# A change to a kernel

A Trainium2 kernel in raw Bass. Each change is traced through the code before it is run; then its result is given, and at the end why.

## The inputs

From the reference program:

~~~python
kernel_name = 'mk_decoder_preln_d1_seqx_r8_5ca915'
~~~

The reference program's inputs, by name, type and shape:

~~~text
x: float32 [8, 256, 128]
ctx_1024: float32 [8, 256, 128]
L0_attn_latent_queries: float32 [1, 64, 16, 8]
L0_attn_W_k: float32 [128, 128]
L0_attn_W_v: float32 [128, 128]
L0_attn_W_g: float32 [1024, 128]
L0_attn_W_p: float32 [128, 128]
L0_xattn_igate_kernel: float32 [384, 4]
L0_xattn_igate_bias: float32 [4]
L0_xattn_fgate_kernel: float32 [384, 4]
L0_xattn_fgate_bias: float32 [4]
L0_xattn_rms_scale: float32 [32]
L0_ffn_gate_w: float32 [8, 128]
L0_ffn_we_gate: float32 [8, 128, 128]
L0_ffn_we_up: float32 [8, 128, 128]
L0_ffn_we_down: float32 [8, 128, 128]
L0_ffn_ws_gate: float32 [256, 128]
L0_ffn_ws_up: float32 [256, 128]
L0_ffn_ws_down: float32 [128, 256]
~~~

## The kernel

This version passes the check below. Parts that the changes do not touch are left out, as marked.

~~~python
from contextlib import ExitStack
import numpy as np
import concourse.bass as bass
from concourse import mybir
ALU = mybir.AluOpType
ACT = mybir.ActivationFunctionType
AX_X = mybir.AxisListType.X
F32 = mybir.dt.float32
BF16 = mybir.dt.bfloat16
U32 = mybir.dt.uint32
B, T, C = 8, 256, 128
P = 128
TT = T // P
NT = B * TT
H, L, D = 16, 64, 8
HP = H // 2
NH, HD = 4, 32
BH = B * NH
E, I = 8, 128
NSH = 2
CAP = 640
BLK = 4
NB = NT // BLK
WV = 2 * D + 1
VCOLS = (HP - 1) * TT * WV + P
# ... lines 26 to 33 stand in the diff
    inv = (np.float32(1.0) / np.float32(10000.0) ** (np.arange(0, D, 2, dtype=np.float32) / np.float32(D))).astype(np.float32)
    ang = pos[None, :] * inv[(np.arange(C) % D) // 2][:, None]
    sign = np.where(np.arange(C) % 2 == 0, -1.0, 1.0).astype(np.float32)[:, None]
    latent = np.where(np.arange(L)[None, :] <= (np.arange(P) % L)[:, None], 0.0, NEG)
    i = np.arange(P)
    return {
        "ident": np.eye(P, dtype=np.float32),
        "rope_cos": np.cos(ang).astype(np.float32),
        "rope_sin": (np.sin(ang) * sign).astype(np.float32),
        "latent_mask": np.tile(latent, (1, 8)).astype(np.float32),
# ... lines 44 to 47 left out
class Chain:
    def __init__(self, eng, sem):
        self.eng, self.sem, self.total, self.base, self.k = eng, sem, 0, 0, 0
    def loop(self, t, per):
        self.total += self.k
        self.base, self.per, self.k = self.total + t * per, per, 0
# ... lines 54 to 57 left out
    def count(self, ins):
        self.k += 1
        ins.then_inc(self.sem, 1)
    def wait(self):
        self.eng.wait_ge(self.sem, self.base + self.k)
    def step(self, ins):
        self.count(ins)
        self.wait()
def decoder_layer(nc, a, out):
    scale = 1.0 / float(np.sqrt(D))
    qk_scale = 1.0 / float(np.sqrt(HD))
    with ExitStack() as ctx:
        def sb(name, shape, dt=F32):
            return ctx.enter_context(nc.sbuf_tensor(name, shape, dt))
        def pb(name, shape):
            return ctx.enter_context(nc.psum_tensor(name, shape, F32))
        def sem(name):
            return ctx.enter_context(nc.semaphore(name))
# ... lines 76 to 78 left out
        ctxT = sb("ctxT_s", [C, B * T])
        wk, wkr, wv, wp = (sb(n, [C, C]) for n in ("wk", "wkr", "wv", "wp"))
        wg = sb("wg", [C, H * L])
        qblk = sb("qblk_s", [C, HP, P])
        we_g, we_u, we_d = (sb(n, [P, E + NSH, P]) for n in ("we_g_s", "we_u_s", "we_d_s"))
        gate_w = sb("gate_w_s", [C, 96])
        kq, kk, kv = (sb(n, [C, B, 2 * BH]) for n in ("kq_s", "kk_s", "kv_s"))
        gate_bias = sb("gate_bias_s", [2 * BH, 1])
        rms = sb("rms_s", [P, TT, C])
        ident, ident_b = sb("ident_s", [P, P]), sb("ident_b", [P, P], BF16)
        cos, sin = sb("cos", [C, P]), sb("sin", [C, P])
        latent_mask, latent_mask_b = sb("latent_mask_s", [P, 512]), sb("latent_mask_b", [P, 512], BF16)
        causal, causal_b = sb("causal_s", [P, P]), sb("causal_b", [P, P], BF16)
        before, before_b = sb("before_s", [P, P]), sb("before_b", [P, P], BF16)
# ... lines 93 to 103 stand in the diff
        vaug = sb("vaug", [P, VCOLS])
        s_max, s_sub, prob, pT = sb("s_max", [P, 16]), sb("s_sub", [P, 1024]), sb("prob", [P, 1024]), sb("pT", [P, 1024])
        g_max, g_sub, g_exp = sb("g_max", [P, TT, H]), sb("g_sub", [P, TT, 1024]), sb("g_exp", [P, TT, 1024])
        eT = sb("eT", [P, HP, T])
        a_rden, a_n0, a_n1 = sb("a_rden", [P, HP, TT]), sb("a_n0", [P, HP, D]), sb("a_n1", [P, HP, D])
        lat = sb("lat", [P, HP, 32])
        wu, wnT = sb("wu", [P, 2, T]), sb("wnT", [C, T])
        w_rden, wn = sb("w_rden", [P, NH * HP]), sb("wn", [P, TT, C])
        krow, gr = sb("krow", [2 * BH, T]), sb("gr", [2 * BH, T])
# ... lines 113 to 127 left out
        top8, idx8, idxf = sb("top8", [P, NT, 8]), sb("idx8", [P, NT, 8], U32), sb("idxf", [P, 2, NT])
        wsum, wrec, w2 = sb("wsum", [P, NT]), sb("wrec", [P, NT]), sb("w2", [P, 2, NT])
        oh0, oh1, ohb = sb("oh0", [P, E, NT]), sb("oh1", [P, E, NT]), sb("ohb", [P, E, NT], BF16)
        carry, tot, pre, pos = (sb(n, [P, E, NT]) for n in ("carry", "tot", "pre", "pos"))
        ow0, ow1, ow, comb = (sb(n, [P, E, NT]) for n in ("ow0", "ow1", "ow", "comb"))
        act_warm = sb("act_warm", [P, 1])
        si = [sb(f"si{i}", [P, BLK * P]) for i in range(2)]
        hh = [sb(f"hh{i}", [P, BLK * P]) for i in range(2)]
        yw = [sb(f"yw{i}", [P, BLK, C]) for i in range(2)]
# ... lines 137 to 143 stand in the diff
        dve_own, act_own, pool_own = sem("dve_own"), sem("act_own"), sem("pool_own")
        krow_mm, krow_a = sem("krow_mm"), sem("krow_a")
        kv_mm, g_mm, s_mm, pt_mm, at_mm, et_mm = (sem(n) for n in ("kv_mm", "g_mm", "s_mm", "pt_mm", "at_mm", "et_mm"))
        wt_mm, wtr_mm, wn_mm, pr_mm, xn_mm, q_mm = (sem(n) for n in ("wt_mm", "wtr_mm", "wn_mm", "pr_mm", "xn_mm", "q_mm"))
# ... lines 148 to 157 stand in the diff
        lg_mm, lsub_v, lexp_a, ohb_v, cnt_mm, comb_v = (sem(n) for n in ("lg_mm", "lsub_v", "lexp_a", "ohb_v", "cnt_mm", "comb_v"))
        gu_mm, si_a, hh_v, dn_mm, yw_v, acc_p, fin_v = (sem(n) for n in ("gu_mm", "si_a", "hh_v", "dn_mm", "yw_v", "acc_p", "fin_v"))
        block = ctx.enter_context(nc.Block())
        x_dram = a["x"].rearrange("b (n p) d -> p (b n) d", p=P)
# ... lines 162 to 168 stand in the diff
        toks = lambda b: bass.ds(b * T, T)
# ... lines 170 to 180 stand in the diff
                sp.dma_start(dst[:], a[src]).then_inc(exp_ld, 16)
            def load_kv(b, par):
                for h in range(NH):
                    rows = slice(HD * h, HD * h + HD)
                    sp.dma_start(kTm[par][rows, h, :], a["ctxT"][rows, toks(b)]).then_inc(kv_ld[par], 16)
                sp.dma_start(vv[par][:], ctx_dram[b]).then_inc(kv_ld[par], 16)
            sp.wait_ge(const_p, 2)
            load_kv(0, 0)
            load_kv(1, 1)
            with sp.Fori(0, B // 2 - 1) as i:
                for par in range(2):
                    sp.wait_ge(pv_mm, 2 * i + par + 1)
                    load_kv(2 * i + par + 2, par)
            with sp.Fori(0, NB) as k:
                sp.wait_ge(fin_v, k + 1)
                sp.dma_start(out_dram[:, bass.ds(k * BLK, BLK), :], x[:, bass.ds(k * BLK, BLK), :]).then_inc(out_st, 16)
            sp.wait_ge(out_st, 16 * NB)
        @block.gpsimd
# ... lines 199 to 204 stand in the diff
            pool.memset(kTm[1][:], 0.0).then_inc(const_p, 1)
# ... lines 206 to 239 stand in the diff
            def sum_experts(k, first):
                for e in range(1, E):
                    pool.wait_ge(yw_v, k * E + e + 1)
                    if e > 1:
                        pool.wait_ge(acc_p, k * (E - 1) + e - 1)
                    elif not first:
                        pool.wait_ge(fin_v, k)
                    pool.tensor_tensor(acc[:], acc[:] if e > 1 else yw[0][:], yw[e % 2][:], ALU.add).then_inc(acc_p, 1)
            sum_experts(0, True)
            with pool.Fori(1, NB) as k:
                sum_experts(k, False)
# ... lines 251 to 259 stand in the diff
                    act.wait_ge(et_mm, 2 * b + n - 1)
                act.activation(g_exp[:, n, :], g_sub[:, n, :], ACT.Exp, scale=scale).then_inc(ge_a, 1)
            def copy_xnT(b):
# ... lines 263 to 288 stand in the diff
                if front:
                    act.wait_ge(pt_mm, t + 1)
# ... lines 291 to 307 stand in the diff
            own.step(act.activation(f_abs[f, :], gr[f, :], ACT.Abs))
            own.step(act.activation(f_exp[f, :], f_abs[f, :], ACT.Exp, scale=-1.0))
            act.activation(f_log[f, :], f_exp[f, :], ACT.Ln, bias=1.0).then_inc(flog_a, 1)
            act.wait_ge(m_v, 1)
            act.activation(em[:], m_row[:], ACT.Exp, scale=-1.0).then_inc(em_a, 1)
            act.wait_ge(rowT_v, 1)
            def mix_step(t, front=True, mid=True, tail=True):
                def decays(h):
                    act.wait_ge(d_mm, 4 * t + h + 1)
                    if mid or h >= 2:
                        act.wait_ge(c_v, 4 * t + h - 1)
                    d = halves(ps0, h)
                    g0 = rowT[:, 0, 0, bass.ds(t * NH + h, 1)]
                    g1 = rowT[:, 0, 1, bass.ds(t * NH + h, 1)]
                    act.activation(decay[:, h % 2, 0:T], d[:, 0:T], ACT.Exp, bias=g0).then_inc(d_a, 1)
                    act.activation(decay[:, h % 2, T:T + P], d[:, T:T + P], ACT.Exp, bias=g1).then_inc(d_a, 1)
                if front:
                    decays(0)
                    decays(1)
                if mid:
                    act.wait_ge(pv_mm, t)
                    if tail:
                        act.wait_ge(ht_mm, t - 1)
                    act.copy(hs[:], ps2[:, 0:T])
                    act.copy(ss[:], ps2[:, 512:512 + T]).then_inc(hs_a, 1)
                if front:
                    decays(2)
                if mid:
                    act.wait_ge(ht_mm, t)
# ... lines 337 to 342 stand in the diff
                    act.wait_ge(x3_mm, t - 1)
# ... lines 344 to 350 stand in the diff
            act.wait_ge(lsub_v, 1)
            act.activation(lexp[:], lsub[:], ACT.Exp).then_inc(lexp_a, 1)
            act.wait_ge(lexp_a, 1)
            act.activation(act_warm[:], lexp[:, 0, 0:1], ACT.Silu)
            def silus(k, first):
                for j in range(E + NSH):
                    n = k * (E + NSH) + j
                    act.wait_ge(gu_mm, n + 1)
                    if not first or j >= 2:
                        act.wait_ge(hh_v, n - 1)
                    act.activation(si[j % 2][:], halves(ps0, j), ACT.Silu).then_inc(si_a, 1)
# ... lines 362 to 365 left out
        def _(dve):
            own = Chain(dve, dve_own)
            tt = dve.tensor_tensor
            def stats(b, bn):
                for n in range(TT):
                    own.count(dve.bn_stats(bn[:, n, :], x[:, b * TT + n, :]))
            def moments(bn, mv, done):
                for n in range(TT):
                    ins = dve.bn_aggr(mv[:, n, :], bn[:, n, :])
# ... lines 375 to 388 stand in the diff
            own.step(dve.memset(lat[:], 0.0))
            for h2 in range(2):
                own.step(dve.memset(lat[64 * h2:64 * h2 + 64, :, 2 * D + h2:2 * D + h2 + 1], 1.0))
            own.step(dve.memset(vaug[:], 0.0))
            va = vaug[:, 0:HP * TT * WV].rearrange("q (p n j) -> q p n j", p=HP, n=TT)
            for n in range(TT):
                own.step(dve.memset(va[64 * n:64 * n + 64, :, n, 2 * D:WV], 1.0))
            own.step(dve.memset(zeros[:], 0.0))
            own.step(dve.memset(ones_f[:], 1.0))
# ... lines 398 to 416 stand in the diff
                    dve.wait_ge(used, used_count)
                v = ps[:].rearrange("p (g l) -> p g l", g=n_groups)
                own.step(dve.tensor_reduce(mx, v, AX_X, ALU.max))
                tt(dst.rearrange("p (g l) -> p g l", g=n_groups), v, mx.unsqueeze(2).to_broadcast([P, n_groups, L]),
                   ALU.subtract).then_inc(done, 1)
            def step(t, front=True, nxt=True, tail=True):
                first = not tail
                if nxt:
                    stats(t + 1, bn1)
                if front:
                    dve.wait_ge(kv_mm, t + 1)
                    if not first:
# ... lines 429 to 451 stand in the diff
                    own.step(dve.reciprocal(w_rden[:].rearrange("p (g h) -> p g h", h=2), w[:, :, 2 * D:2 * D + 2]))
                    tt(wn[:].rearrange("p n (g h d) -> p (n g) h d", h=2, d=D),
                       w[:, :, 0:2 * D].rearrange("p g (h d) -> p g h d", h=2),
                       w_rden[:].rearrange("p (g h) -> p g h", h=2).unsqueeze(3).to_broadcast([P, TT * HP, 2, D]),
                       ALU.mult).then_inc(wn_v, 1)
                if front:
                    subtract_max(ps2, H, g_max[:, 1, :], g_sub[:, 1, :], g_mm, 2 * t + 2,
                                 None if first else ge_a, 2 * t, gsub_v)
                if tail:
                    dve.wait_ge(pr_mm, t)
                    tt(x[:, tiles(t - 1), :], x[:, tiles(t - 1), :], ps4[:, 0:T].rearrange("p (n c) -> p n c", n=TT),
# ... lines 463 to 468 stand in the diff
                if front:
                    dve.wait_ge(at_mm, t + 1)
                    av = ps1[:].rearrange("q (p w) -> q p w", p=HP)
                    den = av[:, :, 0:TT * WV].rearrange("q p (n j) -> q p n j", n=TT)[:, :, :, 2 * D]
                    own.step(dve.reciprocal(a_rden[:], den))
                    for h2 in range(2):
                        r = slice(64 * h2, 64 * h2 + 64)
                        for n, dst in enumerate((a_n0, a_n1)):
# ... lines 477 to 482 stand in the diff
                                stats(t - 1, bn2)
                    if tail:
                        moments(bn2, mv2, var2_v)
# ... lines 486 to 499 stand in the diff
            dve.wait_ge(gates_mm, 1)
            dve.wait_ge(krow_a, 1)
            tt(gr[:], ps3[0:2 * BH, 0:T], krow[:], ALU.add).then_inc(gr_v, 1)
            dve.wait_ge(gr_v, 1)
            own.step(dve.tensor_scalar(f_min[f, :], gr[f, :], 0.0, None, ALU.min))
            dve.wait_ge(flog_a, 1)
            own.step(tt(logf[:], f_min[f, :], f_log[f, :], ALU.subtract))
            own.step(dve.tensor_tensor_scan(cs[:], logf[:], zeros[:], 0.0, ALU.add, ALU.add))
            tt(gi[:], gr[0:BH, :], cs[:], ALU.subtract).then_inc(gi_v, 1)
            dve.wait_ge(gi_v, 1)
            own.step(dve.tensor_tensor_scan(top[:], gi[:], gi[:], -3.0e38, ALU.max, ALU.max))
            tt(m_row[:], cs[:], top[:], ALU.add).then_inc(m_v, 1)
# ... lines 512 to 518 left out
            dve.tensor_copy(neg3[2 * BH:3 * BH, :], neg_r2[:]).then_inc(neg3_v, 1)
            dve.wait_ge(rowT_mm, 1)
            dve.tensor_copy(rowT[:].rearrange("p a n r -> p (a n r)"), ps4[:, 0:4 * BH]).then_inc(rowT_v, 1)
            dve.wait_ge(rowT_v, 1)
            def mix_step(t, par, front=True, mid=True, tail=True):
                def weigh(h):
# ... lines 525 to 528 left out
                    dve.scalar_tensor_tensor(out=cc[par][:, h, :], in0=halves(ps1, h)[:, 0:384], scalar=qk_scale,
                                             in1=decay[:, h % 2, :], op0=ALU.mult, op1=ALU.mult).then_inc(c_v, 1)
                if tail:
                    dve.wait_ge(y2_p, t - 1)
                    tt(x[:, tiles(t - 2), :], x[:, tiles(t - 2), :], y2[:], ALU.add).then_inc(x2_v, 1)
                    dve.wait_ge(x2_v, t - 1)
                if front:
                    weigh(0)
# ... lines 537 to 542 stand in the diff
                    moments(bn3, mv3, var3_v)
                if front:
                    weigh(2)
                if mid:
                    dve.wait_ge(ht_mm, t)
                    sums = ps3[:, 0:T].rearrange("p (n h d) -> p n h d", n=TT, h=NH)[:, :, :, 0]
                    tt(n4[:], sums, rowT[:, 1, :, bass.ds((t - 1) * NH, NH)], ALU.max).then_inc(n4_v, 1)
                    dve.wait_ge(n4_v, t)
                    own.step(dve.tensor_scalar(n4e[:], n4[:], RMS_EPS, None, ALU.add))
# ... lines 552 to 555 left out
                    dve.scalar_tensor_tensor(out=v4[:], in0=s4[:], scalar=1.0 / HD, in1=r4s[:],
                                             op0=ALU.mult, op1=ALU.mult).then_inc(var4_v, 1)
                if front:
                    weigh(3)
                if mid:
                    dve.wait_ge(rs4_p, t)
                    own.step(tt(f4[:], r4[:], rs4[:], ALU.mult))
                    if tail:
                        dve.wait_ge(y2_p, t - 1)
# ... lines 565 to 576 stand in the diff
            mix_step(2, 0)
            with dve.Fori(1, B // 2 - 0 - 1) as i:
                own.loop(i - 1, 2 * MIX_DVE_STEPS)
                mix_step(2 * i + 1, 1)
                mix_step(2 * i + 2, 0)
            own.end(B // 2 - 2)
            mix_step(B - 1, 1)
            mix_step(B, 0, front=False)
            mix_step(B + 1, 1, front=False, mid=False)
# ... lines 586 to 589 left out
            tt(lsub[:], lg, bc(lmax[:]), ALU.subtract).then_inc(lsub_v, 1)
# ... lines 591 to 597 left out
            dve.wait_ge(exp_ld, 16 * len(exp_loads))
# ... lines 599 to 609 left out
            tt(ohb[:], oh0[:], oh1[:], ALU.add).then_inc(ohb_v, 1)
# ... lines 611 to 616 left out
            dve.scalar_tensor_tensor(out=comb[:], in0=pos[:], scalar=float(CAP), in1=ow[:],
                                     op0=ALU.is_lt, op1=ALU.mult).then_inc(comb_v, 1)
            dve.wait_ge(comb_v, 1)
            def experts(k, first):
                def hidden(j):
# ... lines 622 to 625 left out
                    tt(hh[j % 2][:], halves(ps1, j), si[j % 2][:], ALU.mult).then_inc(hh_v, 1)
                def weighted(e):
# ... lines 628 to 630 left out
                    tt(yw[e % 2][:], halves(ps2, e).rearrange("p (n c) -> p n c", n=BLK),
                       comb[:, e, bass.ds(k * BLK, BLK)].unsqueeze(2).to_broadcast([P, BLK, C]), ALU.mult).then_inc(yw_v, 1)
# ... lines 633 to 638 left out
                own.step(tt(fin[:], xb, ps3[:].rearrange("p (n c) -> p n c", n=BLK), ALU.add))
                dve.wait_ge(acc_p, (k + 1) * (E - 1))
                tt(xb, fin[:], acc[:], ALU.add).then_inc(fin_v, 1)
            experts(0, True)
            with dve.Fori(1, NB) as k:
                own.loop(k - 1, 1)
                experts(k, False)
            own.end(NB - 1)
# ... lines 647 to 667 stand in the diff
                    if not first:
                        pe.wait_ge(eT_a, 2 * t - 1 + n)
                    for j in range(2):
                        ins = mm(ps[:, 512 * j:512 * j + 512], xnT[:, n * P:(n + 1) * P], wg[:, 512 * j:512 * j + 512],
                                 start=True, stop=True)
                    ins.then_inc(g_mm, 1)
                if front:
                    pe.wait_ge(xnT_a, t + 1)
                    mm(ps3[:, 0:P], wk[:], xkT[:], start=True, stop=True)
                    mm(ps3[:, P:2 * P], wkr[:], xkT[:], start=True, stop=True)
                    mm(ps3[:, 2 * P:3 * P], xkT[:], wv[:], start=True, stop=True).then_inc(kv_mm, 1)
                    gates(0, ps0)
                if tail:
                    pe.wait_ge(eT_a, 2 * t)
                    pe.wait_ge(lat_v, t)
                    if q:
                        pe.wait_ge(x1_v, t - 1)
                    for p in range(HP):
                        r = 32 * (p % 4)
                        ins = mm(ps4[r:r + 32, T * (p // 4):T * (p // 4) + T], lat[:, p, :], eT[:, p, :],
                                 start=True, stop=True)
# ... lines 689 to 694 stand in the diff
                        bank = ps1[:, 512 * half:512 * half + 512]
                        mm(bank, ident_b[:], latent_mask_b[:], start=True, stop=True)
                        for j in range(4):
                            ins = mm(bank[:, P * j:P * j + P], qblk[:, 4 * half + j, :], kT[:], start=False, stop=True,
# ... lines 699 to 738 stand in the diff
                        ins = pe.transpose(ps[:, p * P:(p + 1) * P], g_exp[:, n, p * P:(p + 1) * P], ident[:])
# ... lines 740 to 751 stand in the diff
            with pe.Fori(2, B - 1) as t:
# ... lines 753 to 758 stand in the diff
                ins = mm(ps3[0:2 * BH, 0:T], kq[:, b, :], qT[:, b * T:(b + 1) * T], start=(b == 0), stop=(b == B - 1))
            ins.then_inc(gates_mm, 1)
            pe.wait_ge(gi_v, 1)
            pe.wait_ge(em_a, 1)
            for i, src in enumerate((gi, em)):
                for n in range(TT):
                    o = (TT * i + n) * BH
                    ins = pe.transpose(ps4[:, o:o + BH], src[:, n * P:(n + 1) * P], ident[0:BH, 0:BH])
            ins.then_inc(rowT_mm, 1)
            pe.wait_ge(neg3_v, 1)
            pe.wait_ge(rowT_v, 1)
            def mix_step(t, par, front=True, mid=True, tail=True):
                def scores(h):
# ... lines 772 to 778 left out
                    mm(d[:, T:T + P], ident_b[:], causal_b[:], start=False, stop=True, skip_group_check=True).then_inc(d_mm, 1)
# ... lines 780 to 784 left out
                if front:
                    pe.wait_ge(kv_ld[par], KV_LOADS * 16 * ((t - par) // 2 + 1) if isinstance(t, int) else kv_count[0])
                    scores(0)
                    scores(1)
                if mid:
                    pe.wait_ge(c_v, 4 * t)
                    if tail:
                        pe.wait_ge(x3_a, t - 2) if x3_guard(t) else None
# ... lines 793 to 805 left out
                if mid:
# ... lines 807 to 810 left out
                    for src, ps in ((hs, ps4), (ss, ps3)):
                        for n in range(TT):
                            ins = pe.transpose(ps[:, n * P:(n + 1) * P], src[:, n * P:(n + 1) * P], ident[:])
                    ins.then_inc(ht_mm, 1)
# ... lines 815 to 821 stand in the diff
                        pe.wait_ge(x3_a, t - 2)
                    for n in range(TT):
                        ins = pe.transpose(ps2[:, n * P:(n + 1) * P], xn3[:, n, :], ident[:])
                    ins.then_inc(x3_mm, 1)
            x3_guard = lambda t: not isinstance(t, int) or t > 2
            kv_count = [0]
            mix_step(0, 0, mid=False, tail=False)
            mix_step(1, 1, tail=False)
# ... lines 830 to 838 left out
            pe.wait_ge(exp_ld, 16 * len(exp_loads))
# ... lines 840 to 848 left out
            mm(ps3[:, P:2 * P], ones_b[:], ohf, start=True, stop=True).then_inc(cnt_mm, 1)
            def experts(k, first):
                def up(j):
# ... lines 852 to 857 left out
                    mm(halves(ps1, j), we_u[:, e, :], cols, start=True, stop=True).then_inc(gu_mm, 1)
                def down(j):
# ... lines 860 to 862 left out
                    if j == 0:
                        pe.wait_ge(comb_v, 1) if first else pe.wait_ge(fin_v, k)
                    if not shared and (not first or j - NSH >= 2):
                        pe.wait_ge(yw_v, k * E + j - NSH - 1)
                    ps = ps3[:] if shared else halves(ps2, j)
# ... lines 868 to 880 left out
def kernel(x, ctx_1024, L0_attn_latent_queries, L0_attn_W_k, L0_attn_W_v, L0_attn_W_g, L0_attn_W_p,
# ... lines 882 to 888 left out
    qblk = np.zeros((H, D, HP, 2, L), np.float32)
# ... lines 890 to 906 left out
    arrays = {
# ... lines 908 to 912 left out
        "gate_bias": con(np.concatenate([np.tile(L0_xattn_igate_bias, B), np.tile(L0_xattn_fgate_bias, B)])[:, None]),
        "rms": con(np.broadcast_to(np.tile(L0_xattn_rms_scale, NH), (P, TT, C))),
# ... lines 915 to 921 left out
    ins = {n: nc.dram_tensor(f"in_{n}", v.shape, mybir.dt.from_np(v.dtype), kind="ExternalInput").ap() for n, v in arrays.items()}
# ... lines 923 to 926 left out
~~~

## The check

Each version is built for the chip and then run in the instruction-level simulator with its race detector on. The run must end, and the outputs must be finite and agree with the reference within bounds. A version can fail by a data race, a semaphore race, a deadlock, NaN or inf, wrong values, a read of memory that it has not written, or a refusal by the build. The simulator fills memory that was never written with NaN and refuses most reads of bytes that still belong to an earlier tile.

## Change 1, to the kernel above

~~~diff
--- before.py
+++ after.py
@@ -26,8 +26,8 @@
 LN_EPS = 1e-5
 RMS_EPS = 1e-6
 KV_LOADS = NH + 1
-ATTN_DVE_STEPS = 21
-MIX_DVE_STEPS = 9
+ATTN_DVE_STEPS = 18
+MIX_DVE_STEPS = 8
 NEG = -1.0e30
 def constants():
     pos = np.concatenate([np.arange(L) + n * P for n in range(TT)]).astype(np.float32)
@@ -93,11 +93,13 @@
         ones_b, ones_f = sb("ones_b", [P, P], BF16), sb("ones_f", [P, HD])
         pick = sb("pick", [3 * BH, BH, P], BF16)
         ids = sb("ids", [P, E, NT])
+        minus = sb("minus", [P, TT])
         mhalf, ln_eps, rms_eps = sb("mhalf", [P, TT * NH]), sb("ln_eps", [P, TT]), sb("rms_eps", [P, TT, NH])
         bn1, bn2, bn3 = (sb(f"bn{i}", [P, TT, 6]) for i in (1, 2, 3))
         mv1, mv2, mv3 = (sb(f"mv{i}", [P, TT, 2]) for i in (1, 2, 3))
         ve1, ve2, ve3 = (sb(f"ve{i}", [P, TT]) for i in (1, 2, 3))
         rs1, rs2, rs3 = (sb(f"rs{i}", [P, TT]) for i in (1, 2, 3))
+        nb1, nb2, nb3 = (sb(f"nb{i}", [P, TT]) for i in (1, 2, 3))
         xn1, xn2, xn3 = (sb(f"xn{i}", [P, TT, C]) for i in (1, 2, 3))
         xnT, xkT = sb("xnT", [C, T]), sb("xkT", [C, P])
         k1, k2, kT = sb("k1", [C, P]), sb("k2", [C, P]), sb("kT", [C, P])
@@ -137,7 +139,7 @@
         acc, fin = sb("acc", [P, BLK, C]), sb("fin", [P, BLK, C])
         ps0, ps1, ps2 = pb("ps0", [P, 1024]), pb("ps1", [P, 1024]), pb("ps2", [P, 1024])
         ps3, ps4 = pb("ps3", [P, 512]), pb("ps4", [P, 512])
-        x_ld, attn_ld, rows_ld, mix_ld, exp_ld = (sem(n) for n in ("x_ld", "attn_ld", "rows_ld", "mix_ld", "exp_ld"))
+        x0_ld, x_ld, attn_ld, mask_ld, rows_ld, exp_ld = (sem(n) for n in ("x0_ld", "x_ld", "attn_ld", "mask_ld", "rows_ld", "exp_ld"))
         kv_ld = [sem(f"kv_ld{i}") for i in range(2)]
         out_st = sem("out_st")
         const_v, const_p = sem("const_v"), sem("const_p")
@@ -148,10 +150,10 @@
         ge_a, p_a, wu_a, wnT_a, xnT_a, pT_a, eT_a, qT_a = (sem(n) for n in ("ge_a", "p_a", "wu_a", "wnT_a", "xnT_a", "pT_a", "eT_a", "qT_a"))
         var1_v, var2_v, var3_v = sem("var1_v"), sem("var2_v"), sem("var3_v")
         rs1_p, rs2_p, rs3_p = sem("rs1_p"), sem("rs2_p"), sem("rs3_p")
-        xn1_v, xn2_v, xn3_v = sem("xn1_v"), sem("xn2_v"), sem("xn3_v")
-        kT_v, v_v, gsub_v, ssub_v, lat_v, wn_v, x1_v = (sem(n) for n in ("kT_v", "v_v", "gsub_v", "ssub_v", "lat_v", "wn_v", "x1_v"))
-        kkv_v, gates_mm, gr_v, flog_a, m_v, em_a, gi_v, neg3_v, rowT_mm, rowT_v = (
-            sem(n) for n in ("kkv_v", "gates_mm", "gr_v", "flog_a", "m_v", "em_a", "gi_v", "neg3_v", "rowT_mm", "rowT_v"))
+        xn1_a, xn2_a, xn3_a = sem("xn1_a"), sem("xn2_a"), sem("xn3_a")
+        kT_v, v_a, gsub_v, ssub_v, lat_v, wn_v, x1_v = (sem(n) for n in ("kT_v", "v_a", "gsub_v", "ssub_v", "lat_v", "wn_v", "x1_v"))
+        kkv_a, gates_mm, gr_v, flog_a, m_v, em_a, gi_v, neg3_v, rowT_mm, rowT_v = (
+            sem(n) for n in ("kkv_a", "gates_mm", "gr_v", "flog_a", "m_v", "em_a", "gi_v", "neg3_v", "rowT_mm", "rowT_v"))
         d_mm, qk_mm, d_a, c_v, pv_mm, hs_a, ht_mm = (sem(n) for n in ("d_mm", "qk_mm", "d_a", "c_v", "pv_mm", "hs_a", "ht_mm"))
         sq_a, n4_v, var4_v, rs4_p, y_v, y2_p, x2_v, x3_mm, x3_a = (
             sem(n) for n in ("sq_a", "n4_v", "var4_v", "rs4_p", "y_v", "y2_p", "x2_v", "x3_mm", "x3_a"))
@@ -162,7 +164,8 @@
         ctx_dram = a["ctx"].rearrange("b (n p) d -> b p n d", p=P)
         out_dram = out.rearrange("b (n p) d -> p (b n) d", p=P)
         attn_loads = ((wk, "wkT"), (wkr, "wkrT"), (wv, "wvT"), (cos, "rope_cos"), (sin, "rope_sin"), (wg, "wgT"),
-                      (qblk, "qblk"), (latent_mask, "latent_mask"), (wp, "wpT"), (causal, "causal_mask"), (before, "before"))
+                      (qblk, "qblk"), (wp, "wpT"))
+        mask_loads = ((latent_mask, "latent_mask"), (causal, "causal_mask"), (before, "before"))
         rows_loads = ((ctxT, "ctxT"), (kq, "kq"), (kk, "kk"), (kv, "kv"), (gate_bias, "gate_bias"), (rms, "rms"))
         exp_loads = ((gate_w, "gate_w"), (ids, "expert_ids"), (we_g, "we_g"), (we_u, "we_u"), (we_d, "we_d"))
         tiles = lambda b: bass.ds(b * TT, TT)
@@ -170,11 +173,11 @@
         halves = lambda ps, j: ps[:, 512 * (j % 2):512 * (j % 2) + 512]
         @block.sync
         def _(sp):
-            sp.dma_start(ident[:], a["ident"]).then_inc(x_ld, 16)
-            for half in (slice(0, 2), slice(2, NT)):
-                sp.dma_start(x[:, half, :], x_dram[:, half, :]).then_inc(x_ld, 16)
+            sp.dma_start(x[:, 0:TT, :], x_dram[:, 0:TT, :]).then_inc(x0_ld, 16)
+            sp.dma_start(ident[:], a["ident"]).then_inc(x0_ld, 16)
             for dst, src in attn_loads:
                 sp.dma_start(dst[:], a[src]).then_inc(attn_ld, 16)
+            sp.dma_start(x[:, TT:NT, :], x_dram[:, TT:NT, :]).then_inc(x_ld, 16)
             for dst, src in rows_loads:
                 sp.dma_start(dst[:], a[src]).then_inc(rows_ld, 16)
             for dst, src in exp_loads:
@@ -199,6 +202,7 @@
         def _(pool):
             own = Chain(pool, pool_own)
             own.step(pool.memset(mhalf[:], -0.5))
+            own.step(pool.memset(minus[:], -1.0))
             own.step(pool.memset(ln_eps[:], LN_EPS))
             own.step(pool.memset(rms_eps[:], RMS_EPS))
             pool.memset(kTm[0][:], 0.0).then_inc(const_p, 1)
@@ -206,34 +210,42 @@
             def root(var_ready, b, var, eps, ve, rs, done):
                 pool.wait_ge(var_ready, b + 1)
                 own.step(pool.tensor_tensor(ve, var, eps, ALU.add))
-                pool.tensor_tensor(rs, ve, mhalf[:, 0:TT] if var.shape[-1] == TT else mh4, ALU.pow).then_inc(done, 1)
+                pool.tensor_tensor(rs, ve, mh4, ALU.pow).then_inc(done, 1)
+            def scale_bias(var_ready, b, mv, ve, rs, nb, applied, done):
+                pool.wait_ge(var_ready, b + 1)
+                if not (isinstance(b, int) and b == 0):
+                    pool.wait_ge(applied, b)
+                own.count(pool.tensor_tensor(nb, mv[:, :, 0], minus[:], ALU.mult))
+                own.step(pool.tensor_tensor(ve, mv[:, :, 1], ln_eps[:], ALU.add))
+                own.step(pool.tensor_tensor(rs, ve, mhalf[:, 0:TT], ALU.pow))
+                pool.tensor_tensor(nb, nb, rs, ALU.mult).then_inc(done, 1)
             mh4 = mhalf[:].rearrange("p (n h) -> p n h", n=TT)
             def attn_step(t, first=False, last=False, front=True, tail=True):
                 if front:
-                    root(var1_v, t + 1, mv1[:, :, 1], ln_eps[:], ve1[:], rs1[:], rs1_p)
-                if tail:
-                    root(var2_v, t - 1, mv2[:, :, 1], ln_eps[:], ve2[:], rs2[:], rs2_p)
-            root(var1_v, 0, mv1[:, :, 1], ln_eps[:], ve1[:], rs1[:], rs1_p)
+                    scale_bias(var1_v, t + 1, mv1, ve1[:], rs1[:], nb1[:], xn1_a, rs1_p)
+                if tail:
+                    scale_bias(var2_v, t - 1, mv2, ve2[:], rs2[:], nb2[:], xn2_a, rs2_p)
+            scale_bias(var1_v, 0, mv1, ve1[:], rs1[:], nb1[:], xn1_a, rs1_p)
             attn_step(0, tail=False)
             with pool.Fori(1, B - 1) as t:
-                own.loop(t - 1, 2)
+                own.loop(t - 1, 6)
                 attn_step(t)
             own.end(B - 2)
             attn_step(B - 1, front=False)
             attn_step(B, front=False)
             def mix_step(t, mid=True, tail=True):
                 if tail:
-                    root(var3_v, t - 2, mv3[:, :, 1], ln_eps[:], ve3[:], rs3[:], rs3_p)
+                    scale_bias(var3_v, t - 2, mv3, ve3[:], rs3[:], nb3[:], xn3_a, rs3_p)
                 if mid:
                     root(var4_v, t - 1, v4[:], rms_eps[:], ve4[:], rs4[:], rs4_p)
                     pool.wait_ge(y_v, t)
                     if tail:
                         pool.wait_ge(x2_v, t - 1)
                     pool.tensor_tensor(y2[:], y1[:], rms[:], ALU.mult).then_inc(y2_p, 1)
-            pool.wait_ge(kkv_v, 2)
+            pool.wait_ge(kkv_a, 2)
             mix_step(1, tail=False)
             with pool.Fori(2, B + 1) as t:
-                own.loop(t - 2, 2)
+                own.loop(t - 2, 4)
                 mix_step(t)
             own.end(B - 1)
             mix_step(B + 1, mid=False)
@@ -251,9 +263,12 @@
         @block.scalar
         def _(act):
             own = Chain(act, act_own)
-            act.wait_ge(krow_mm, 1)
-            act.wait_ge(rows_ld, 16 * len(rows_loads))
-            act.activation(krow[:], ps4[0:2 * BH, 0:T], ACT.Identity, bias=gate_bias[:]).then_inc(krow_a, 1)
+            for dst, src in mask_loads:
+                act.dma_start(dst[:], a[src]).then_inc(mask_ld, 16)
+            def context_rows():
+                act.wait_ge(krow_mm, 1)
+                act.wait_ge(rows_ld, 16 * len(rows_loads))
+                act.activation(krow[:], ps1[0:2 * BH, 0:T], ACT.Identity, bias=gate_bias[:]).then_inc(krow_a, 1)
             def exp_gates(b, n, first):
                 act.wait_ge(gsub_v, 2 * b + n + 1)
                 if not first:
@@ -263,26 +278,48 @@
                 act.wait_ge(xn_mm, b + 1)
                 act.copy(xkT[:].rearrange("c (n t) -> c n t", n=TT), ps3[:, 0:T].rearrange("c (n t) -> c n t", n=TT)[:, :, 0:L])
                 act.copy(xnT[:], ps3[:, 0:T]).then_inc(xnT_a, 1)
+            def normalise(t, rs, nb, xn, ready, used, done, first):
+                act.wait_ge(ready, t + 1)
+                if not first:
+                    act.wait_ge(used, t)
+                for n in range(TT):
+                    ins = act.activation(xn[:, n, :], x[:, t * TT + n, :], ACT.Identity, bias=nb[:, n:n + 1], scale=rs[:, n:n + 1])
+                ins.then_inc(done, 1)
+            normalise(0, rs1, nb1, xn1, rs1_p, xn_mm, xn1_a, True)
             copy_xnT(0)
             def step(t, front=True, nxt=True, tail=True, q=True):
                 if front:
-                    exp_gates(t, 0, not tail)
+                    act.wait_ge(kT_v, t + 1)
+                    if tail:
+                        act.wait_ge(at_mm, t)
+                    vps = ps3[:, 2 * P:3 * P].rearrange("q (p j) -> q p j", p=HP)
+                    va = vaug[:, 0:HP * TT * WV].rearrange("q (p n j) -> q p n j", p=HP, n=TT)
+                    act.copy(va[0:64, :, 0, 0:2 * D], vps[0:64])
+                    act.copy(va[64:128, :, 1, 0:2 * D], vps[64:128]).then_inc(v_a, 1)
+                if q:
+                    normalise(t - 2, rs2, nb2, xn2, rs2_p, q_mm, xn2_a, isinstance(t, int) and t == 2)
+                if nxt:
+                    normalise(t + 1, rs1, nb1, xn1, rs1_p, xn_mm, xn1_a, False)
                 if tail:
                     act.wait_ge(wt_mm, t)
                     act.copy(wu[:].rearrange("p g t -> p (g t)"), ps4[:]).then_inc(wu_a, 1)
                 if front:
-                    act.wait_ge(ssub_v, t + 1)
-                    if tail:
-                        act.wait_ge(pt_mm, t)
-                    act.activation(prob[:], s_sub[:], ACT.Exp, scale=scale).then_inc(p_a, 1)
+                    exp_gates(t, 0, not tail)
                 if q:
                     act.wait_ge(q_mm, t - 1)
                     act.copy(qT[:, toks(t - 2)], ps3[:, T:2 * T]).then_inc(qT_a, 1)
                 if front:
-                    exp_gates(t, 1, not tail)
-                if tail:
-                    act.wait_ge(wn_mm, t)
-                    act.copy(wnT[:], ps4[:, 0:T]).then_inc(wnT_a, 1)
+                    act.wait_ge(ssub_v, t + 1)
+                    if tail:
+                        act.wait_ge(pt_mm, t)
+                    act.activation(prob[:], s_sub[:], ACT.Exp, scale=scale).then_inc(p_a, 1)
+                def copy_eT(n, ps):
+                    act.wait_ge(et_mm, 2 * t + n + 1)
+                    act.copy(eT[:, :, n * P:(n + 1) * P], ps[:].rearrange("p (h t) -> p h t", h=HP)).then_inc(eT_a, 1)
+                if front:
+                    if tail:
+                        act.wait_ge(wt_mm, t)
+                    copy_eT(0, ps0)
                 if nxt:
                     act.wait_ge(g_mm, 2 * t + 2)
                     copy_xnT(t + 1)
@@ -291,17 +328,19 @@
                     if tail:
                         act.wait_ge(at_mm, t)
                     act.copy(pT[:], ps1[:]).then_inc(pT_a, 1)
-                    if tail:
-                        act.wait_ge(wt_mm, t)
-                    for n, ps in enumerate((ps0, ps2)):
-                        act.wait_ge(et_mm, 2 * t + n + 1)
-                        act.copy(eT[:, :, n * P:(n + 1) * P], ps[:].rearrange("p (h t) -> p h t", h=HP)).then_inc(eT_a, 1)
+                if tail:
+                    act.wait_ge(wn_mm, t)
+                    act.copy(wnT[:], ps4[:, 0:T]).then_inc(wnT_a, 1)
+                if front:
+                    exp_gates(t, 1, not tail)
+                    copy_eT(1, ps2)
             step(0, tail=False, q=False)
             step(1, q=False)
             with act.Fori(2, B - 1) as t:
                 step(t)
             step(B - 1, nxt=False)
             step(B, front=False, nxt=False)
+            context_rows()
             step(B + 1, front=False, nxt=False, tail=False)
             act.wait_ge(gr_v, 1)
             f = slice(BH, 2 * BH)
@@ -337,6 +376,8 @@
                     if tail:
                         act.wait_ge(var4_v, t - 1)
                     act.activation(sq[:].rearrange("p g d -> p (g d)"), ps4[:, 0:T], ACT.Square).then_inc(sq_a, 1)
+                if tail:
+                    normalise(t - 2, rs3, nb3, xn3, rs3_p, x3_mm, xn3_a, isinstance(t, int) and t == 2)
                 if front:
                     decays(3)
                 if tail:
@@ -344,7 +385,8 @@
                     act.copy(xT[:, toks(t - 2)], ps2[:, 0:T]).then_inc(x3_a, 1)
             mix_step(0, mid=False, tail=False)
             mix_step(1, tail=False)
-            with act.Fori(2, B) as t:
+            mix_step(2)
+            with act.Fori(3, B) as t:
                 mix_step(t)
             mix_step(B, front=False)
             mix_step(B + 1, front=False, mid=False)
@@ -375,14 +417,7 @@
                     if n < TT - 1:
                         own.count(ins)
                 ins.then_inc(done, 1)
-            def normalise(b, mv, rs, xn, done):
-                for n in range(TT):
-                    ins = dve.tensor_scalar(xn[:, n, :], x[:, b * TT + n, :], mv[:, n, 0:1], rs[:, n:n + 1],
-                                            ALU.subtract, ALU.mult)
-                    if n < TT - 1:
-                        own.step(ins)
-                ins.then_inc(done, 1)
-            dve.wait_ge(x_ld, 48)
+            dve.wait_ge(x0_ld, 32)
             stats(0, bn1)
             own.wait()
             moments(bn1, mv1, var1_v)
@@ -398,19 +433,16 @@
             own.step(dve.memset(ones_b[:], 1.0))
             own.step(dve.memset(carry[:], 1.0))
             own.step(dve.memset(carry[:, :, 0:1], 0.0))
-            dve.wait_ge(attn_ld, 16 * len(attn_loads))
             own.step(dve.tensor_copy(ident_b[:], ident[:]))
+            dve.wait_ge(mask_ld, 16 * len(mask_loads))
             own.step(dve.tensor_copy(latent_mask_b[:], latent_mask[:]))
             own.step(dve.tensor_copy(causal_b[:], causal[:]))
             own.step(dve.tensor_copy(before_b[:], before[:]))
             for part in range(3):
                 dve.tensor_copy(pick[BH * part:BH * part + BH],
                                 ident[0:BH, 0:BH].unsqueeze(2).to_broadcast([BH, BH, P])).then_inc(const_v, 1)
-            dve.wait_ge(rs1_p, 1)
-            normalise(0, mv1, rs1, xn1, xn1_v)
-            dve.wait_ge(rows_ld, 16 * len(rows_loads))
-            tt(kk[:], kk[:], kv[:], ALU.add).then_inc(kkv_v, 1)
-            dve.tensor_scalar(rms[:], rms[:], 1.0, None, ALU.add).then_inc(kkv_v, 1)
+            dve.wait_ge(x_ld, 16)
+            dve.wait_ge(attn_ld, 16 * len(attn_loads))
             def subtract_max(ps, n_groups, mx, dst, ready, count, used, used_count, done):
                 dve.wait_ge(ready, count)
                 if used is not None:
@@ -429,23 +461,15 @@
                         dve.wait_ge(s_mm, t)
                     own.step(tt(k1[:], ps3[:, 0:P], cos[:], ALU.mult))
                     own.step(tt(k2[:], ps3[:, P:2 * P], sin[:], ALU.mult))
+                    if nxt:
+                        dve.wait_ge(rs1_p, t + 1)
                     tt(kT[:], k1[:], k2[:], ALU.add).then_inc(kT_v, 1)
                 if nxt:
                     moments(bn1, mv1, var1_v)
                 if front:
-                    if not first:
-                        dve.wait_ge(at_mm, t)
-                    vps = ps3[:, 2 * P:3 * P].rearrange("q (p j) -> q p j", p=HP)
-                    own.step(dve.tensor_copy(va[0:64, :, 0, 0:2 * D], vps[0:64]))
-                    dve.tensor_copy(va[64:128, :, 1, 0:2 * D], vps[64:128]).then_inc(v_v, 1)
-                if front:
                     subtract_max(ps0, H, g_max[:, 0, :], g_sub[:, 0, :], g_mm, 2 * t + 1,
                                  None if first else ge_a, 2 * t - 1, gsub_v)
                     subtract_max(ps1, 16, s_max[:], s_sub[:], s_mm, t + 1, None if first else p_a, t, ssub_v)
-                if nxt:
-                    dve.wait_ge(rs1_p, t + 2)
-                    dve.wait_ge(xn_mm, t + 1)
-                    normalise(t + 1, mv1, rs1, xn1, xn1_v)
                 if tail:
                     dve.wait_ge(wtr_mm, t)
                     w = ps4[:].rearrange("p (g j) -> p g j", j=32)
@@ -463,6 +487,7 @@
                        ALU.add).then_inc(x1_v, 1)
                     dve.wait_ge(x1_v, t)
                     if not front:
+                        dve.wait_ge(rs2_p, t - 1)
                         stats(t - 1, bn2)
                         own.wait()
                         moments(bn2, mv2, var2_v)
@@ -477,6 +502,8 @@
                             o = WV * n + D * h2
                             if h2 == 1 and n == 0:
                                 own.wait()
+                                if tail:
+                                    dve.wait_ge(rs2_p, t - 1)
                             own.count(tt(dst[r], av[r, :, o:o + D],
                                          a_rden[r, :, n:n + 1].to_broadcast([64, HP, D]), ALU.mult))
                             if tail and h2 == n == 0:
@@ -486,14 +513,14 @@
                         dve.wait_ge(wt_mm, t)
                     own.step(tt(lat[0:64, :, 0:D], a_n0[0:64], a_n1[0:64], ALU.add))
                     tt(lat[64:128, :, D:2 * D], a_n0[64:128], a_n1[64:128], ALU.add).then_inc(lat_v, 1)
-                if tail:
-                    dve.wait_ge(rs2_p, t)
-                    normalise(t - 1, mv2, rs2, xn2, xn2_v)
             step(0, tail=False)
             with dve.Fori(1, B - 1) as t:
                 own.loop(t - 1, ATTN_DVE_STEPS)
                 step(t)
             own.end(B - 2)
+            dve.wait_ge(rows_ld, 16 * len(rows_loads))
+            tt(kk[:], kk[:], kv[:], ALU.add).then_inc(kkv_a, 1)
+            dve.tensor_scalar(rms[:], rms[:], 1.0, None, ALU.add).then_inc(kkv_a, 1)
             step(B - 1, nxt=False)
             step(B, front=False, nxt=False)
             f = slice(BH, 2 * BH)
@@ -537,6 +564,8 @@
                 if tail:
                     stats(t - 2, bn3)
                     own.wait()
+                    if x3_guard(t):
+                        dve.wait_ge(rs3_p, t - 2)
                 if front:
                     weigh(1)
                 if tail:
@@ -565,12 +594,6 @@
                     tt(y1[:].rearrange("p n (h d) -> p (n h) d", h=NH), ps4[:, 0:T].rearrange("p (g d) -> p g d", d=HD),
                        f4[:].rearrange("p n h -> p (n h)").unsqueeze(2).to_broadcast([P, TT * NH, HD]),
                        ALU.mult).then_inc(y_v, 1)
-                if tail:
-                    dve.wait_ge(rs3_p, t - 1)
-                    dve.wait_ge(var3_v, t - 1)
-                    if x3_guard(t):
-                        dve.wait_ge(x3_mm, t - 2)
-                    normalise(t - 2, mv3, rs3, xn3, xn3_v)
             x3_guard = lambda t: not isinstance(t, int) or t > 2
             mix_step(0, 0, mid=False, tail=False)
             mix_step(1, 1, tail=False)
@@ -647,21 +670,21 @@
         @block.tensor
         def _(pe):
             mm = pe.matmul
-            pe.wait_ge(rows_ld, 16 * len(rows_loads))
-            pe.wait_ge(kkv_v, 1)
-            for b in range(B):
-                ins = mm(ps4[0:2 * BH, 0:T], kk[:, b, :], ctxT[:, b * T:(b + 1) * T], start=(b == 0), stop=(b == B - 1))
-            ins.then_inc(krow_mm, 1)
+            def context_rows():
+                pe.wait_ge(rows_ld, 16 * len(rows_loads))
+                pe.wait_ge(kkv_a, 1)
+                pe.wait_ge(lat_v, B)
+                for b in range(B):
+                    ins = mm(ps1[0:2 * BH, 0:T], kk[:, b, :], ctxT[:, b * T:(b + 1) * T], start=(b == 0), stop=(b == B - 1))
+                ins.then_inc(krow_mm, 1)
             def transpose_xn(b):
-                pe.wait_ge(xn1_v, b + 1)
+                pe.wait_ge(xn1_a, b + 1)
                 for n in range(TT):
                     ins = pe.transpose(ps3[:, n * P:(n + 1) * P], xn1[:, n, :], ident[:])
                 ins.then_inc(xn_mm, 1)
-            pe.wait_ge(x_ld, 48)
+            pe.wait_ge(x0_ld, 32)
             transpose_xn(0)
             pe.wait_ge(attn_ld, 16 * len(attn_loads))
-            pe.wait_ge(const_v, 3)
-            pe.wait_ge(krow_a, 1)
             def step(t, front=True, nxt=True, tail=True, q=True):
                 first = not tail
                 def gates(n, ps):
@@ -689,6 +712,8 @@
                     ins.then_inc(wt_mm, 1)
                 if front:
                     pe.wait_ge(kT_v, t + 1)
+                    if first:
+                        pe.wait_ge(const_v, 3)
                     if not first:
                         pe.wait_ge(lat_v, t)
                     for half in range(2):
@@ -699,40 +724,26 @@
                                      skip_group_check=True)
                     ins.then_inc(s_mm, 1)
                 if q:
-                    pe.wait_ge(xn2_v, t - 1)
+                    pe.wait_ge(xn2_a, t - 1)
                     if front:
-                        pe.wait_ge(v_v, t + 1)
+                        pe.wait_ge(v_a, t + 1)
                     for n in range(TT):
                         ins = pe.transpose(ps3[:, T + n * P:T + n * P + P], xn2[:, n, :], ident[:])
                     ins.then_inc(q_mm, 1)
+                if front:
+                    gates(1, ps2)
                 if tail:
                     pe.wait_ge(wu_a, t)
                     for n in range(TT):
                         for g in range(2):
                             ins = pe.transpose(ps4[:, (2 * n + g) * P:(2 * n + g + 1) * P], wu[:, g, n * P:(n + 1) * P], ident[:])
                     ins.then_inc(wtr_mm, 1)
-                if front:
-                    gates(1, ps2)
-                if tail:
-                    pe.wait_ge(wn_v, t)
-                    for n in range(TT):
-                        ins = pe.transpose(ps4[:, n * P:(n + 1) * P], wn[:, n, :], ident[:])
-                    ins.then_inc(wn_mm, 1)
                 if nxt:
-                    pe.wait_ge(v_v, t + 1)
                     if q:
                         pe.wait_ge(qT_a, t - 1)
+                    else:
+                        pe.wait_ge(v_a, t + 1)
                     transpose_xn(t + 1)
-                if front:
-                    pe.wait_ge(p_a, t + 1)
-                    for p in range(HP):
-                        ins = pe.transpose(ps1[:, p * P:(p + 1) * P], prob[:, p * P:(p + 1) * P], ident[:])
-                    ins.then_inc(pt_mm, 1)
-                if tail:
-                    pe.wait_ge(wnT_a, t)
-                    for n in range(TT):
-                        ins = mm(ps4[:, n * P:(n + 1) * P], wnT[:, n * P:(n + 1) * P], wp[:], start=True, stop=True)
-                    ins.then_inc(pr_mm, 1)
                 def transpose_gates(n, ps):
                     pe.wait_ge(ge_a, 2 * t + n + 1)
                     for p in range(HP):
@@ -740,12 +751,27 @@
                     ins.then_inc(et_mm, 1)
                 if front:
                     transpose_gates(0, ps0)
+                    pe.wait_ge(p_a, t + 1)
+                    for p in range(HP):
+                        ins = pe.transpose(ps1[:, p * P:(p + 1) * P], prob[:, p * P:(p + 1) * P], ident[:])
+                    ins.then_inc(pt_mm, 1)
+                if tail:
+                    pe.wait_ge(wn_v, t)
+                    for n in range(TT):
+                        ins = pe.transpose(ps4[:, n * P:(n + 1) * P], wn[:, n, :], ident[:])
+                    ins.then_inc(wn_mm, 1)
+                if front:
                     pe.wait_ge(pT_a, t + 1)
-                    pe.wait_ge(v_v, t + 1)
                     for p in range(HP):
                         w = p * TT * WV
                         ins = mm(ps1[:, p * P:(p + 1) * P], pT[:, p * P:(p + 1) * P], vaug[:, w:w + P], start=True, stop=True)
                     ins.then_inc(at_mm, 1)
+                if tail:
+                    pe.wait_ge(wnT_a, t)
+                    for n in range(TT):
+                        ins = mm(ps4[:, n * P:(n + 1) * P], wnT[:, n * P:(n + 1) * P], wp[:], start=True, stop=True)
+                    ins.then_inc(pr_mm, 1)
+                if front:
                     transpose_gates(1, ps2)
             step(0, tail=False, q=False)
             step(1, q=False)
@@ -753,6 +779,7 @@
                 step(t)
             step(B - 1, nxt=False)
             step(B, front=False, nxt=False)
+            context_rows()
             step(B + 1, front=False, nxt=False, tail=False)
             pe.wait_ge(qT_a, B)
             for b in range(B):
@@ -815,7 +842,7 @@
                 if front:
                     scores(3)
                 if tail:
-                    pe.wait_ge(xn3_v, t - 1)
+                    pe.wait_ge(xn3_a, t - 1)
                     if mid:
                         pe.wait_ge(hs_a, t)
                     else:
~~~

### Trace

1. Hunks in order.
- Constants: `ATTN_DVE_STEPS` 21 to 18, `MIX_DVE_STEPS` 9 to 8.
- New SBUF: `minus`, `nb1..nb3`.
- Semaphores: `x0_ld` and `mask_ld` arrive, `mix_ld` leaves. `xn*_v`, `v_v` and `kkv_v` become `xn*_a`, `v_a` and `kkv_a`.
- Loads: masks split out and issued from ACT; the later x tiles move behind the attention loads.
- Pool: `scale_bias`, loops of 6 and 4.
- ACT: `normalise`, the V copies, a reordered step, `context_rows` on ps1, `mix_step(2)` peeled.
- DVE: normalise and V copies removed, waits on `rs1_p`, `rs2_p`, `rs3_p` added, `kk`/`rms` work moved.
- PE: krow moves to ps1 after `step(B)`, `const_v` moves, gates, transposes and projections reorder.

2. Chain counts. Removed from the attention step on DVE: one `own.step` in each of two normalise calls (n=0 only, TT=2) and `own.step(dve.tensor_copy(va[0:64...` . That is 3, and 21-3=18. Mix loses one, 9-1=8. Pool `scale_bias` has one `count` and two `step`, so 3. Two calls give 6; one call plus the one step in `root` gives 4. All four constants agree.

3. Start-up loads. `x0_ld` receives x tiles 0..1 and ident, 32 in total; DVE and PE both wait 32, so no partial count is trusted. `x_ld` gets one DMA and DVE waits 16 before `step(0)`, whose `stats(1, bn1)` reads tiles 2..3. ACT reads x for batch 1 only after `rs1_p`>=2, which follows `var1_v`>=2 and hence that wait. Masks: 48 on `mask_ld`, waited by DVE before the bf16 copies. `attn_loads` now has 8 entries; both waits use `len(attn_loads)`. `cos` and `sin` are read after it.

4. Does PE read `latent_mask_b` or `ident_b` too soon? `if first: pe.wait_ge(const_v, 3)` stands before the first mask matmul in step 0. The DVE copies before `pick` are chained by `own.step`, so count 3 covers them.

5. New operands. `minus[P,TT]` is written by a stepped memset before use. `nb = -mean`, then `nb*rs`; ACT forms rs*x+nb = (x-mean)*rs, and the ScalarE page of the Trainium skill gives func(scale*in+bias) with per-partition pointers allowed. On Pool, `own.step` on `ve` waits for the counted `nb` also; `rs` is waited before the last product.

6. Reuse of mv1, rs1, nb1. Batch t+1 moments on DVE follow `dve.wait_ge(rs1_p, t + 1)`: at t=0 count 1, at t=3 count 4, at t=6 count 7. Each means Pool has read the previous mean and variance. Pool before writing nb1 for b waits `xn1_a`>=b, meaning ACT finished b-1. For mv2, step t waits `rs2_p`>=t-1 before moments of t-1, in both the front and the non-front branch. For mv3, mix t=3 waits `rs3_p`>=1; t=2 is the first write.

7. xn buffers. ACT `normalise(t+1)` waits `xn_mm`>=t+1, so the transpose of xn1 for t is complete. `normalise(t-2)` for xn2 waits `q_mm`>=t-2; the transpose in step t-1 raised it to t-2. In the loop, t=2 waits for 0. For xn3, `x3_mm`>=t-2, skipped at peeled t=2. At B+1=9 it waits `rs3_p`>=8 and `x3_mm`>=7; Pool's `mix_step(B+1)` supplies the former.

8. ps3. DVE reads columns 0:256 in k1 and k2, each stepped, then increments `kT_v`. ACT waits `kT_v`>=t+1 before reading 256:384. So ACT and DVE do not collide in the bank, a case the PSUM page of the Trainium skill calls an error even for two reads. PE then overwrites: with q and front it waits `v_a`>=t+1; without q but with nxt (steps 0, 1) it waits `v_a` too. `transpose_xn` after q waits `qT_a`>=t-1. Step B writes after `xn2_a`>=7, which ACT raises after the step 7 qT copy in its strict FIFO. Next kv waits `xnT_a`, later still on ACT.

9. vaug. The wait `v_v` before the `at` matmul is gone. Every front step has q or nxt: 0 and 1 by nxt, 2..6 both, 7 by q. Hence `v_a` was already awaited. ACT overwrites after `at_mm`>=t, and DVE's memsets precede `kT_v`.

10. Could the new order deadlock? Middle trip t=3.
- PE: kv, gates0, wt, s, q, gates1, wtr, xn(4), et0, pt, wn, at, pr, et1.
- ACT: V copy, xn2(1), xn1(4), wu, exp0, qT, prob, eT0, xnT(4), pT, wnT, exp1, eT1.
- DVE: kT, moments, ps0 max, ps1 max, wn, ps2 max, x1 after pr, lat after at.
- xn2(1) needs `rs2_p`>=2, from Pool's trip 2 after DVE's step 2. xn1(4) needs `rs1_p`>=5, from moments that DVE issues early in step 3.
- DVE at `wtr_mm` needs wu, which ACT does without any later DVE result. PE at wn needs `wn_v`, issued before the ps2 max. PE at et1 needs exp1, which needs `gsub_v`, raised before DVE blocks on `pr_mm`; pr stands before et1 on PE and needs wnT, before exp1 on ACT. No cycle.

11. eT, ps0, ps2, ps4. `copy_eT(0)` follows `wt_mm`>=t when tail, so eT is free. gates0 waits `eT_a`>=2t-1 and gates1 2t, matching one increment per copy. ps4 alternates wt, wu, wtr, wn, wn transpose, wnT, pr, x1, each with its wait; wt from t=2 waits `x1_v`>=t-1. ps1 goes s, `p_a`, pt, `pT_a`, at, `lat_v`.

12. Context rows. PE waits `lat_v`>=8, the last DVE read of ps1, plus `rows_ld` and `kkv_a`>=1 raised before DVE's `step(B-1)`. ACT reads after `krow_mm`. DVE waits `krow_a` before gr; PE later waits `rowT_v`, so mixing cannot overwrite ps1 early. ACT calls it after `step(B)`, PE likewise, so the order matches. Pool waits `kkv_a`>=2 for rms.

13. Mix order at t=3. ACT waits `rs3_p`>=2 before decays(3). Pool needs `var3_v`>=2, which DVE raises after weigh(1), needing no decays later than decays(1). Pool also needs `xn3_a`>=1, from ACT's mix 2. Nothing that ACT's normalise needs in this trip is behind DVE weigh(3). PE waits `xn3_a`>=2 after scores(3). No cycle. x tile t-2 is updated before the moments, so ACT reads the new value. ACT's `mix_step(2)` plus Fori(3,B) covers 2..7 once each.

14. Lines left out hold parts of the mix scores and any stray old name; nothing printed still uses a removed semaphore. SBUF growth is 32 bytes of data per partition. The riskiest new access is ACT's read of V from ps3 beside DVE's rope reads; `act.wait_ge(kT_v, t + 1)` closes it, and `pe.wait_ge(v_a, t + 1)` closes its overwrite. No fault was found, so the forecast is a pass.

Verdict before the run: it passes the check (chance of passing: 86 in 100).

### Result

The version passed the check.

## Why change 1 passed

A near version failed with a data race:

~~~text
RaceCondition: Single-core race (core 0)
WRITE(nb3) without proper synchronization with prior op READ(nb3) which is Activation instruction #251, but this WRITE is only synchronized with Activation instructions through #250.
Prior Instruction I-788 : ACT Activation wait:S[x3_mm]>=6 out=[dt.float32@xn3_set:[[256, 128], [1, 128]]] in=[dt.float32@x_res_set+1536:[[2048, 128], [1, 128]], dt.float32@nb3_set:[[2, 128], [1, 1]], dt.float32@rs3_set:[[2, 128], [1, 1]], 0] func=ActivationFunctionType.Identity 
[cut]
~~~

From that version to this one:

~~~diff
--- before.py
+++ after.py
@@ -212,6 +212,8 @@
                 own.step(pool.tensor_tensor(ve, var, eps, ALU.add))
                 pool.tensor_tensor(rs, ve, mh4, ALU.pow).then_inc(done, 1)
-            def scale_bias(var_ready, b, mv, ve, rs, nb, done):
+            def scale_bias(var_ready, b, mv, ve, rs, nb, applied, done):
                 pool.wait_ge(var_ready, b + 1)
+                if not (isinstance(b, int) and b == 0):
+                    pool.wait_ge(applied, b)
                 own.count(pool.tensor_tensor(nb, mv[:, :, 0], minus[:], ALU.mult))
                 own.step(pool.tensor_tensor(ve, mv[:, :, 1], ln_eps[:], ALU.add))
@@ -221,8 +223,8 @@
             def attn_step(t, first=False, last=False, front=True, tail=True):
                 if front:
-                    scale_bias(var1_v, t + 1, mv1, ve1[:], rs1[:], nb1[:], rs1_p)
-                if tail:
-                    scale_bias(var2_v, t - 1, mv2, ve2[:], rs2[:], nb2[:], rs2_p)
-            scale_bias(var1_v, 0, mv1, ve1[:], rs1[:], nb1[:], rs1_p)
+                    scale_bias(var1_v, t + 1, mv1, ve1[:], rs1[:], nb1[:], xn1_a, rs1_p)
+                if tail:
+                    scale_bias(var2_v, t - 1, mv2, ve2[:], rs2[:], nb2[:], xn2_a, rs2_p)
+            scale_bias(var1_v, 0, mv1, ve1[:], rs1[:], nb1[:], xn1_a, rs1_p)
             attn_step(0, tail=False)
             with pool.Fori(1, B - 1) as t:
@@ -234,5 +236,5 @@
             def mix_step(t, mid=True, tail=True):
                 if tail:
-                    scale_bias(var3_v, t - 2, mv3, ve3[:], rs3[:], nb3[:], rs3_p)
+                    scale_bias(var3_v, t - 2, mv3, ve3[:], rs3[:], nb3[:], xn3_a, rs3_p)
                 if mid:
                     root(var4_v, t - 1, v4[:], rms_eps[:], ve4[:], rs4[:], rs4_p)
~~~

The easiest place to break is the bias buffer that Pool fills and ACT reads. In `scale_bias` the first instruction overwrites `nb`, and ACT's `normalise` reads it as `bias=nb[:, n:n + 1]`. `pool.wait_ge(applied, b)` holds the write for batch b until ACT has finished batch b-1.

The near version lacked that wait. Its message names a write of `nb3` against an ACT read with `wait:S[x3_mm]>=6` and x offset 1536. That is tile 12, so batch 6, n=0; the write is therefore batch 7's. Pool then waited only for `var3_v`>=8. DVE raises that after `dve.wait_ge(rs3_p, t - 2)`, here 7, a count Pool raised itself. It proves that Pool finished batch 6, not that ACT had read it. Now Pool waits `xn3_a`>=7, incremented by ACT's last instruction of batch 6.

By the code, `nb1` and `nb2` in the loop were ordered anyway: `var1_v` follows `kv_mm`, hence ACT's `xnT_a`, and `var2_v` follows `at_mm`, hence `pT_a`, both later on ACT than the reads. The mixing stage has no such chain for batch 7. The rule, that a buffer's rewrite must wait for its reader's completion, comes from the message and the code. Before the change DVE applied the statistics itself and `nb3` did not exist.

On a chip. No chip run of this version is shown, and a pass in the simulator leaves that open.

The trace in hindsight. The forecast was right. Step 6 named the kind of wait that decided it: Pool waits `xn1_a`>=b before writing nb1. It spelled this out for nb1 only; step 13 gave the nb3 case, `xn3_a`>=1 before batch 1. Neither noticed that, of nb1 to nb3, nb3 is the one with no other protection at batch 7, and step 14 ranked the V copy from ps3 as riskiest instead. Step 14 notes that parts of the mix code are left out; the pass settles those, in the simulator.

To carry over. When applying a scale and bias moves to another engine, check that the engine rewriting these small buffers waits on the consumer's completion semaphore, not merely on a count that it raised itself and another engine passed back.
